# A change to a kernel

A Trainium2 kernel in raw Bass. Each change is traced through the code before it is run; then its result is given, and at the end why.

## The inputs

From the reference program:

~~~python
kernel_name = 'mk_flamingo_gated_d1_seqx_r8_9ce867'
~~~

The reference program's inputs, by name, type and shape:

~~~text
x: float32 [16, 64, 128]
ctx_1024: float32 [16, 64, 128]
mask_BxS2_bf0: bool [16, 64]
g_xattn: float32 [1]
g_ffn: float32 [1]
L0_xattn_Wq: float32 [128, 128]
L0_xattn_bq: float32 [128]
L0_xattn_Wkv: float32 [128, 256]
L0_xattn_bkv: float32 [256]
L0_xattn_Wout: float32 [128, 128]
L0_xattn_bout: float32 [128]
L0_ffn_router_w: float32 [128, 8]
L0_ffn_router_b: float32 [8]
L0_ffn_w_c_fc: float32 [8, 128, 512]
L0_ffn_b_c_fc: float32 [8, 1, 512]
L0_ffn_w_gate: float32 [8, 128, 512]
L0_ffn_b_gate: float32 [8, 1, 512]
L0_ffn_w_c_proj: float32 [8, 512, 128]
L0_ffn_b_c_proj: float32 [8, 1, 128]
~~~

## The kernel

This version passes the check below. Parts that the changes do not touch are left out, as marked.

~~~python
from contextlib import ExitStack
import concourse.bass as bass
from concourse import mybir
F32 = mybir.dt.float32
BF16 = mybir.dt.bfloat16
U8 = mybir.dt.uint8
U32 = mybir.dt.uint32
ALU = mybir.AluOpType
ACT = mybir.ActivationFunctionType
AX_X = mybir.AxisListType.X
EPS = 1e-5
MASKED = -1.0e30
LOAD_FACTOR = 1.2
TOP_K = 2
def gated_attention_moe(nc, x, ctx_in, mask, g_xattn, g_ffn, wq, bq, wkv, bkv, wout, bout,
                        router_w, router_b, w_fc, b_fc, w_gate, b_gate, w_proj, b_proj, out):
    B, T, C = x.shape
    E = router_w.shape[1]
    F = w_fc.shape[2]
    H = 16
    D = C // H
    CAP = int(LOAD_FACTOR * TOP_K * T // E)
    P = 2 * T
    NP = B // 2
    HALF = C // 2
    HH = H // 2
    FC = F // 128
    SLOTS = 2 * CAP
    PS = E * SLOTS
    ES = B * CAP
    GROUPS = [(0, 3), (3, 3), (6, 2)]
    GW = 3 * SLOTS
    SCALE = float(D) ** -0.5
    assert P == 128 and C == 128 and D == 8 and NP == 8 and E == 8
    with ExitStack() as stack:
        def sb(name, shape, dt=F32):
            return stack.enter_context(nc.sbuf_tensor(name, shape, dt))
        def ps(name, shape):
            return stack.enter_context(nc.psum_tensor(name, shape, F32))
        def sem(name):
            return stack.enter_context(nc.semaphore(name))
        x_sb = sb("x_sb", [P, NP, C])
        c_sb = sb("c_sb", [P, NP, C])
        xn = sb("xn", [P, NP, C])
        xnT = sb("xnT", [C, NP * P])
        cT = sb("cT", [C, NP * P])
        wq_sb = sb("wq_sb", [C, C])
        wkv_sb = sb("wkv_sb", [C, 2 * C])
        wout_sb = sb("wout_sb", [C, C])
        b_rows = sb("b_rows", [77, 128])
        bT = sb("bT", [128, 77])
        bq_sb, bk_sb, bv_sb = bT[:, 72:74], bT[:, 74:76], bT[:, 76:77]
        bout_bc = sb("bout_bc", [P, C])
        gx = sb("gx", [P, 1])
        gf = sb("gf", [P, 1])
        tgx = sb("tgx", [P, 1])
        tgf = sb("tgf", [P, 1])
        rw_sb = sb("rw_sb", [C, E])
        rb_bc = sb("rb_bc", [P, E])
        mask_nat = sb("mask_nat", [P, NP, T], U8)
        mask_u8 = sb("mask_u8", [64, NP, T], U8)
        penalty = sb("penalty", [64, NP, T], BF16)
        batch_row = sb("batch_row", [64, P], BF16)
        nmask = sb("nmask", [P, NP])
# ... lines 65 to 70 stand in the diff
        bfc_sb = bT[:, 0:E * FC].rearrange("p (e c) -> p e c", e=E)
        bg_sb = bT[:, E * FC:2 * E * FC].rearrange("p (e c) -> p e c", e=E)
        bp_sb = bT[:, 2 * E * FC:2 * E * FC + E]
        ident = sb("ident", [128, 128])
        hmask = sb("hmask", [P, HH])
        before = sb("before", [P, P], BF16)
        same = sb("same", [P, P], BF16)
        iota_e = sb("iota_e", [P, E])
        iota_s = sb("iota_s", [P, CAP])
        mhalf = sb("mhalf", [P, NP])
        stats = sb("stats", [P, NP, 6])
        mv = sb("mv", [P, NP, 2])
        veps = sb("veps", [P, NP])
        rstd = sb("rstd", [P, NP])
        stats2 = sb("stats2", [P, NP, 6])
# ... lines 86 to 109 stand in the diff
        idf = sb("idf", [P, 2, NP])
        oh = sb("oh", [P, 2, NP, E], BF16)
        pos0 = sb("pos0", [P, NP, E])
        pos1 = sb("pos1", [P, NP, E])
        slot = sb("slot", [P, NP, E])
        slotc = sb("slotc", [P, NP, E])
        dl = sb("dl", [P, NP])
        ex = sb("ex", [P, NP])
# ... lines 118 to 122 left out
        disp = sb("disp", [P, NP, PS])
        coll = sb("coll", [P, NP, PS])
        kflat = kbd[:, :, :].rearrange("p h x -> p (h x)")
        collT = kflat[:, 0:3 * NP * P].rearrange("p (g n t) -> p g n t", g=3, n=NP)
        oT = kflat[:, 3 * NP * P:3 * NP * (P + GW)].rearrange("p (g n w) -> p g n w", g=3, n=NP)
        xe = vbd[:, 0:E * NP * SLOTS].rearrange("p (e n s) -> p e n s", e=E, n=NP)
# ... lines 129 to 131 left out
        osl = sb("osl", [128, 2, 4, C])
        fin = c_sb
        pS = [ps(f"pS{r}", [128, 1024]) for r in range(2)]
        pT2 = ps("pT2", [128, 1024])
        p6 = ps("p6", [128, 512])
        p7 = ps("p7", [128, 512])
        BANKS = [pS[0][:, 0:512], pS[0][:, 512:1024], pS[1][:, 0:512], pS[1][:, 512:1024]]
# ... lines 139 to 142 left out
        ld_bias = sem("ld_bias")
        ld_gate = sem("ld_gate")
        ld_mask = sem("ld_mask")
        ld_wout = sem("ld_wout")
        ld_router = sem("ld_router")
        bT_ps = sem("bT_ps")
        bT_ready = sem("bT_ready")
        ld_exp = [sem(f"ld_exp{e}") for e in range(E)]
        st_out = sem("st_out")
        pool_chain = sem("pool_chain")
        dve_chain = sem("dve_chain")
        c_ident = sem("c_ident")
        c_head = sem("c_head")
# ... lines 156 to 161 stand in the diff
        xn_ready = sem("xn_ready")
        cT_ps = sem("cT_ps")
        cT_ready = sem("cT_ready")
        xT_ps = sem("xT_ps")
        xT_ready = sem("xT_ready")
# ... lines 167 to 182 stand in the diff
        aT_ready = sem("aT_ready")
        y_ps = sem("y_ps")
# ... lines 185 to 191 stand in the diff
        x2T_ready = sem("x2T_ready")
        lg_ps = sem("lg_ps")
        oh_ready = sem("oh_ready")
        pos_ps = sem("pos_ps")
        dl_ready = sem("dl_ready")
        ex_ready = sem("ex_ready")
        disp_ready = sem("disp_ready")
# ... lines 199 to 205 stand in the diff
        z_ready = sem("z_ready")
        f_ps = sem("f_ps")
        oT_ready = sem("oT_ready")
        cT2_ps = sem("cT2_ps")
        collT_ready = sem("collT_ready")
        os_ps = sem("os_ps")
        os_ready = sem("os_ready")
        yf_ps = sem("yf_ps")
# ... lines 214 to 217 left out
        XH = NP // 2
# ... lines 219 to 222 left out
            ins.then_inc(chain, 1)
            eng.wait_ge(chain, count[0])
        block = stack.enter_context(nc.Block())
        @block.sync
        def _(sp):
            for h in range(2):
                sp.dma_start(x_sb[:, h * XH:(h + 1) * XH, :], x_v[:, h * XH:(h + 1) * XH, :]).then_inc(ld_x, 16)
            sp.dma_start(wq_sb[:, :], wq).then_inc(ld_wq, 16)
# ... lines 231 to 241 stand in the diff
            sp.dma_start(gx[:, :], row(g_xattn).broadcast_to([P, 1])).then_inc(ld_gate, 16)
            sp.dma_start(gf[:, :], row(g_ffn).broadcast_to([P, 1])).then_inc(ld_gate, 16)
            sp.dma_start(rw_sb[:, :], router_w).then_inc(ld_router, 16)
            sp.dma_start(rb_bc[:, :], row(router_b).broadcast_to([P, E])).then_inc(ld_router, 16)
            for e in range(E):
                sp.dma_start(wfc_sb[:, e, :], w_fc[e]).then_inc(ld_exp[e], 16)
                sp.dma_start(wg_sb[:, e, :], w_gate[e]).then_inc(ld_exp[e], 16)
                sp.dma_start(wp_sb[:, e, :, :], w_proj[e].rearrange("(c p) o -> p c o", p=128)).then_inc(ld_exp[e], 16)
            for h in range(2):
                sp.wait_ge(fin_ready, h + 1)
                sp.dma_start(out_v[:, h * XH:(h + 1) * XH, :], fin[:, h * XH:(h + 1) * XH, :]).then_inc(st_out, 16)
            sp.wait_ge(st_out, 32)
        @block.gpsimd
        def _(pool):
            n = [0]
            g = nc.gpsimd
            def then(ins):
                link(pool, pool_chain, n, ins)
            then(g.memset(ident[:, :], 0.0))
            g.affine_select(out=ident[:, :], in_=ident[:, :], compare_op=ALU.not_equal, fill=1.0, base=0,
                            pattern=[[-1, 128]], channel_multiplier=1).then_inc(c_ident, 1)
            g.memset(mhalf[:, :], -0.5)
            then(g.memset(hmask[:, :], 1.0))
            for a in range(2):
                part = hmask[64 * a:64 * a + 64, :]
                then(g.affine_select(out=part, in_=part, compare_op=ALU.is_ge, fill=0.0, base=0,
# ... lines 268 to 335 stand in the diff
                cv = coll[q, :, :].rearrange("p n (e a s) -> p (n e) a s", a=2, s=CAP)[:, :, a, :]
                pv = pw[q, :, :].rearrange("p n e -> p (n e)").unsqueeze(2).broadcast_to([T, NP * E, CAP])
                g.tensor_tensor(cv, cv, pv, ALU.mult).then_inc(coll_ready, 1)
                pool.wait_ge(coll_ready, a + 1)
        @block.tensor
        def _(pe):
            mm = nc.tensor.matmul
            pe.wait_ge(c_ident, 1)
            for h in range(2):
                pe.wait_ge(ld_ctx, 16 * 2)
                for j in range(XH):
# ... lines 347 to 353 stand in the diff
            cTv = cT[:, :].rearrange("c (n a j) -> c a n j", a=2, j=T)
            for f in range(2):
                for a in range(2):
                    last = mm(BANKS[2 + f][64 * a:64 * a + 64, :], wkv_sb[:, HALF * f:HALF * f + HALF],
                              cTv[:, a], start=True, stop=True, tile_position=(0, 64 * a))
                last.then_inc(k_ps, 1)
            for h in range(2):
                pe.wait_ge(xn_ready, h + 1)
                for j in range(XH):
                    last = nc.tensor.transpose(pT2[:, 512 * h + 128 * j:512 * h + 128 * j + 128],
                                               xn[:, h * XH + j, :], ident[:, :])
                last.then_inc(xT_ps, 1)
            pe.wait_ge(bT_ready, 1)
            wv = wkv_sb[:, C:2 * C].rearrange("c (m s d) -> c s m d", s=2, d=D)
            for b in range(B):
                for s in range(2):
                    last = mm((p6, p7)[b // 8][64 * s:64 * s + 64, (b % 8) * 64:(b % 8) * 64 + 64],
                              cT[:, b * T:(b + 1) * T], wv[:, s], start=True, stop=True,
                              tile_position=(0, 64 * s))
                if b % 8 == 7:
                    last.then_inc(v_ps, 1)
            pe.wait_ge(xT_ready, 2)
            pe.wait_ge(ld_wq, 16)
            xTv = xnT[:, :].rearrange("c (n a j) -> c a n j", a=2, j=T)
            for f in range(2):
                for a in range(2):
                    last = mm(BANKS[f][64 * a:64 * a + 64, :], wq_sb[:, HALF * f:HALF * f + HALF],
                              xTv[:, a], start=True, stop=True, tile_position=(0, 64 * a))
# ... lines 382 to 401 stand in the diff
                    else:
                        pe.wait_ge(pT_ready, 2 * (p - 1) + h + 1)
# ... lines 404 to 416 stand in the diff
                        for r in range(4):
                            at = (2 * p + a) * 256 + 64 * r + 32 * q
                            m = 2 * r + q
# ... lines 420 to 472 stand in the diff
                    pe.wait_ge(ld_exp[e], 48)
                rhs = xe[:, e, :, :].rearrange("c n s -> c (n s)")
                mm(pS[m % 2][:, 0:ES], wfc_sb[:, e, 128 * c:128 * c + 128], rhs, start=True, stop=True)
                mm(pS[m % 2][:, 512:512 + ES], wg_sb[:, e, 128 * c:128 * c + 128], rhs,
                   start=True, stop=True).then_inc(hg_ps, 1)
            def down(m):
                e, c = divmod(m, FC)
# ... lines 480 to 482 left out
                last = mm(pT2[:, 0:ES], wp_sb[:, e, c, :], z[:, m % 3, :], start=(c == 0), stop=(c == FC - 1))
                if c == FC - 1:
                    last.then_inc(f_ps, 1)
            def turn_coll(i):
# ... lines 487 to 491 left out
                for j in range(4):
                    last = nc.tensor.transpose(pT2[0:w, 512 + 128 * j:512 + 128 * j + 128],
                                               coll[:, 4 * h + j, e0 * SLOTS:e0 * SLOTS + w], ident[:, :])
                last.then_inc(cT2_ps, 1)
            def turn_out(i):
# ... lines 497 to 503 left out
                for j in range(4):
                    last = nc.tensor.transpose(pT2[0:w, 512 + 128 * j:512 + 128 * j + 128],
                                               oT[:, gr, 4 * h + j, 0:w], ident[:, :])
                last.then_inc(os_ps, 1)
            def collect(i):
# ... lines 509 to 511 left out
                for j in range(4):
                    last = mm((p6, p7)[h][:, 128 * j:128 * j + 128], collT[0:w, gr, 4 * h + j, :],
                              osl[0:w, i % 2, j, :], start=(gr == 0 and j == 0), stop=(gr == 2),
                              skip_group_check=True)
                last.then_inc(yf_ps, 1)
# ... lines 517 to 534 left out
        def _(act):
            sc = nc.scalar
            for h in range(2):
                act.dma_start(c_sb[:, h * XH:(h + 1) * XH, :], c_v[:, h * XH:(h + 1) * XH, :]).then_inc(ld_ctx, 16)
            act.dma_start(wkv_sb[:, :], wkv).then_inc(ld_wkv, 16)
            for a in range(2):
                act.dma_start(mask_nat[64 * a:64 * a + 64, :, :],
                              mask.rearrange("(o n a) j -> o a n j", a=2, o=1)[:, a].broadcast_to([64, NP, T])
# ... lines 543 to 545 left out
            for h in range(2):
                act.wait_ge(cT_ps, h + 1)
                sc.activation(cT[:, 512 * h:512 * h + 512], pT2[:, 512 * h:512 * h + 512], ACT.Copy
                              ).then_inc(cT_ready, 1)
            act.wait_ge(bT_ps, 1)
            sc.activation(bT[:, :], p6[:, 0:77], ACT.Copy).then_inc(bT_ready, 1)
            act.wait_ge(bT_ready, 1)
            for f in range(2):
                act.wait_ge(k_ps, f + 1)
                sc.activation(ks[:, 512 * f:512 * f + 512], BANKS[2 + f], ACT.Identity,
# ... lines 556 to 564 stand in the diff
                dst = vbd[:, 2048 * t:2048 * t + 2048].rearrange("p (x w) -> p x w", w=64)
                for s in range(2):
                    for q in range(2):
                        at = 48 * q + 8 * s
                        sc.activation(dst[64 * s:64 * s + 64, :, at:at + 8], src[64 * s:64 * s + 64, :, q, :],
                                      ACT.Copy).then_inc(v_ready, 1)
            act.wait_ge(ld_gate, 48)
            sc.activation(tgx[:, :], gx[:, :], ACT.Tanh).then_inc(tg_ready, 1)
            sc.activation(tgf[:, :], gf[:, :], ACT.Tanh).then_inc(tg_ready, 1)
# ... lines 574 to 584 stand in the diff
                for h in range(2):
# ... lines 586 to 608 stand in the diff
                if m >= 2:
                    act.wait_ge(u_ready, m - 1)
                sc.activation(hs[:, m % 2, :], pS[m % 2][:, 0:ES], ACT.Identity,
                              bias=bfc_sb[:, e, c:c + 1]).then_inc(h_ready, 1)
            def silu(m):
                act.wait_ge(u_ready, m + 1)
                sc.activation(z[:, m % 3, :], hg[:, m % 2, :], ACT.Silu).then_inc(z_ready, 1)
            def expert_out(e):
# ... lines 617 to 619 left out
                sc.activation(oT[:, gr, :, k * SLOTS:(k + 1) * SLOTS],
                              pT2[:, 0:ES].rearrange("c (n s) -> c n s", n=NP), ACT.Identity,
                              bias=bp_sb[:, e:e + 1]).then_inc(oT_ready, 1)
# ... lines 623 to 631 left out
        def _(dve):
            v = nc.vector
            n = [0]
            def then(ins):
                link(dve, dve_chain, n, ins)
            def norm_stats(src, st, m_v, k):
                then(v.bn_stats(st[:, k, :], src[:, k, :]))
                return v.bn_aggr(m_v[:, k, :], st[:, k, :])
            for h in range(2):
                dve.wait_ge(ld_x, 32)
                for k in range(h * XH, (h + 1) * XH):
                    v.bn_stats(stats[:, k, :], x_sb[:, k, :]).then_inc(dve_chain, 1)
                n[0] += XH
                dve.wait_ge(dve_chain, n[0])
                for k in range(h * XH, (h + 1) * XH):
                    last = v.bn_aggr(mv[:, k, :], stats[:, k, :])
                    if k < (h + 1) * XH - 1:
                        last.then_inc(dve_chain, 1)
                        n[0] += 1
                last.then_inc(var_ready, 1)
            for h in range(2):
                dve.wait_ge(rstd_ready, h + 1)
                for k in range(h * XH, (h + 1) * XH):
                    last = v.tensor_scalar(xn[:, k, :], x_sb[:, k, :], mv[:, k, 0:1], rstd[:, k:k + 1],
                                           ALU.subtract, ALU.mult)
                last.then_inc(xn_ready, 1)
            then(v.memset(penalty[:, :, :], 0.0))
            dve.wait_ge(ld_mask, 64)
# ... lines 660 to 697 stand in the diff
                    dve.wait_ge(tg_ready, 2)
                dve.wait_ge(y_ps, p + 1)
# ... lines 700 to 733 stand in the diff
                                idf[:, k, :].unsqueeze(2).broadcast_to([P, NP, E]), ALU.is_equal
                                ).then_inc(oh_ready, 1)
            v.tensor_tensor(dl[:, :], mx[:, :, 1], mx[:, :, 0], ALU.subtract).then_inc(dl_ready, 1)
            dve.wait_ge(pos_ps, 1)
            dve.wait_ge(oh_ready, 2)
            cnt = [p6[:, k * NP * E:(k + 1) * NP * E].rearrange("p (n e) -> p n e", n=NP) for k in range(2)]
            v.scalar_tensor_tensor(out=pos0[:, :, :].rearrange("p n e -> p (n e)"), in0=p6[:, 0:NP * E], scalar=1.0,
                                   in1=oh[:, 0, :, :].rearrange("p n e -> p (n e)"),
                                   op0=ALU.add, op1=ALU.mult).then_inc(dve_chain, 1)
            v.scalar_tensor_tensor(out=pos1[:, :, :].rearrange("p n e -> p (n e)"), in0=p6[:, NP * E:2 * NP * E],
                                   scalar=1.0, in1=oh[:, 1, :, :].rearrange("p n e -> p (n e)"),
                                   op0=ALU.add, op1=ALU.mult).then_inc(dve_chain, 1)
# ... lines 746 to 758 stand in the diff
            then(v.tensor_tensor(pr[:, 1, :], ex[:, :], pr[:, 0, :], ALU.mult))
            for k, w in ((0, pw0), (1, pw1)):
                then(v.tensor_tensor(w[:, :, :], oh[:, k, :, :],
# ... lines 762 to 768 stand in the diff
                v.tensor_tensor(cv, slotc[q, :, :].rearrange("p n e -> p (n e)").unsqueeze(2)
                                .broadcast_to([T, NP * E, CAP]),
                                iota_s[q, :].unsqueeze(1).broadcast_to([T, NP * E, CAP]), ALU.is_equal
                                ).then_inc(slot_ready, 1)
            def gate(m):
                e, c = divmod(m, FC)
                dve.wait_ge(h_ready, m + 1)
                if m >= 2:
                    dve.wait_ge(z_ready, m - 1)
                v.scalar_tensor_tensor(out=hg[:, m % 2, :], in0=pS[m % 2][:, 512:512 + ES],
                                       scalar=bg_sb[:, e, c:c + 1], in1=hs[:, m % 2, :],
                                       op0=ALU.add, op1=ALU.mult).then_inc(u_ready, 1)
            def coll_out(i):
# ... lines 782 to 784 left out
                v.tensor_copy(collT[0:w, gr, 4 * h:4 * h + 4, :].rearrange("s n t -> s (n t)"),
                              pT2[0:w, 512:1024]).then_inc(collT_ready, 1)
            def slots_out(i):
# ... lines 788 to 792 left out
                v.tensor_copy(osl[0:w, i % 2, :, :].rearrange("s n c -> s (n c)"),
                              pT2[0:w, 512:1024]).then_inc(os_ready, 1)
# ... lines 795 to 804 left out
            for h in range(2):
                dve.wait_ge(yf_ps, 5 + h)
                v.scalar_tensor_tensor(out=fin[:, 4 * h:4 * h + 4, :].rearrange("p n c -> p (n c)"),
                                       in0=(p6, p7)[h][:, :], scalar=tgf[:, 0:1],
                                       in1=x2[:, 4 * h:4 * h + 4, :].rearrange("p n c -> p (n c)"),
                                       op0=ALU.mult, op1=ALU.add).then_inc(fin_ready, 1)
# ... lines 811 to 815 left out
def kernel(**inputs):
# ... lines 817 to 826 left out
    for i, (shape, dtype) in enumerate(_OUTS):
# ... lines 828 to 833 left out
~~~

## The check

Each version is built for the chip and then run in the instruction-level simulator with its race detector on. The run must end, and the outputs must be finite and agree with the reference within bounds. A version can fail by a data race, a semaphore race, a deadlock, NaN or inf, wrong values, a read of memory that it has not written, or a refusal by the build. The simulator fills memory that was never written with NaN and refuses most reads of bytes that still belong to an earlier tile. The race detector takes semaphore waits and drains, with what follows from them, as order. Queue order serves between TensorE's matmuls and transposes, except in the row-tile case below; on another engine it does not order a compute instruction's write after an earlier compute instruction's read, whatever the distance. It also counts as data races, when nothing orders them, two engines on one PSUM bank and 32-partition quadrant, reads included; two matmuls from different row tiles of one tiling mode into one bank and quadrant; and two Pool instructions in which different Q7 cores both read or both write the same 16 partitions, the cores being counted from each operand's start partition. A wait on an engine's compute instruction covers its earlier compute instructions. Most reads of SBUF or PSUM bytes last written under another tensor's name are refused, padding included.

## Change 1, to the kernel above

~~~diff
--- before.py
+++ after.py
@@ -65,6 +65,7 @@
         live = sb("live", [P, NP])
         rlive = sb("rlive", [P, NP])
         nanfix = sb("nanfix", [P, NP])
+        xt = sb("xt", [P, NP, C])
         wfc_sb = sb("wfc_sb", [C, E, F])
         wg_sb = sb("wg_sb", [C, E, F])
         wp_sb = sb("wp_sb", [128, E, FC, C])
@@ -86,24 +87,23 @@
         mv2 = sb("mv2", [P, NP, 2])
         veps2 = sb("veps2", [P, NP])
         rstd2 = sb("rstd2", [P, NP])
-        qs = sb("qs", [P, 2, NP * T])
         ks = sb("ks", [P, 2 * NP * T])
         kbd = sb("kbd", [P, HH, 2 * NP * T])
-        qbd = sb("qbd", [P, 2, 2, 2, T])
+        qbd = sb("qbd", [P, 2, NP, 2, T])
         vbd = sb("vbd", [P, B * HH * 32])
         pm = sb("pm", [P, 2, H, T])
-        pn = sb("pn", [P, 2, H, T])
         negmax = sb("negmax", [P, NP, H])
-        ssum = sb("ssum", [P, NP, H])
-        rsum = sb("rsum", [P, NP, H])
-        rsn = sb("rsn", [P, NP, H])
+        ones_q = sb("ones_q", [P, 2, 32])
+        rden = sb("rden", [C, 2, P])
+        bvm = sb("bvm", [C, P])
+        bias_y = sb("bias_y", [P, C])
         pT = sb("pT", [P, 2, HH * P])
         aT = sb("aT", [C, 2, P])
         tb = sb("tb", [P, C])
         xb = sb("xb", [P, NP, C])
         x2 = sb("x2", [P, NP, C])
         xn2 = xn
-        xn2T = sb("xn2T", [C, NP * P])
+        xn2T = sb("xn2T", [C, 2, P])
         lg = sb("lg", [P, NP, E])
         mx = sb("mx", [P, NP, 8])
         ix = sb("ix", [P, NP, 8], U32)
@@ -156,6 +156,7 @@
         c_pair = sem("c_pair")
         c_route = sem("c_route")
         c_zero = sem("c_zero")
+        c_quarter = sem("c_quarter")
         pen_ready = sem("pen_ready")
         var_ready = sem("var_ready")
         rstd_ready = sem("rstd_ready")
@@ -167,16 +168,23 @@
         k_ps = sem("k_ps")
         k_ready = sem("k_ready")
         q_ps = sem("q_ps")
-        q_ready = sem("q_ready")
         v_ps = sem("v_ps")
         v_ready = sem("v_ready")
-        kbd_ready = sem("kbd_ready")
+        kbd_ready_act = sem("kbd_ready_act")
+        kbd_ready_dve = sem("kbd_ready_dve")
         qbd_ready = sem("qbd_ready")
         s_ps = sem("s_ps")
         shifted = sem("shifted")
         exped = sem("exped")
-        rs_ready = sem("rs_ready")
-        normed = sem("normed")
+        bvm_ready = sem("bvm_ready")
+        bvy_ps = sem("bvy_ps")
+        bias_y_ready = sem("bias_y_ready")
+        nan_ready = sem("nan_ready")
+        lg_read = sem("lg_read")
+        x2_stats = sem("x2_stats")
+        disp_zero = sem("disp_zero")
+        xe_ready_act = sem("xe_ready_act")
+        xe_ready_dve = sem("xe_ready_dve")
         pT_ps = sem("pT_ps")
         pT_ready = sem("pT_ready")
         o_ps = sem("o_ps")
@@ -185,7 +193,6 @@
         x2_ready = sem("x2_ready")
         xb_ready = sem("xb_ready")
         tg_ready = sem("tg_ready")
-        var2_ready = sem("var2_ready")
         rstd2_ready = sem("rstd2_ready")
         xn2_ready = sem("xn2_ready")
         x2T_ps = sem("x2T_ps")
@@ -199,7 +206,6 @@
         slot_ready = sem("slot_ready")
         coll_ready = sem("coll_ready")
         xe_ps = sem("xe_ps")
-        xe_ready = sem("xe_ready")
         hg_ps = sem("hg_ps")
         h_ready = sem("h_ready")
         u_ready = sem("u_ready")
@@ -231,11 +237,10 @@
             sp.dma_start(b_rows[0:32, :], b_fc.rearrange("e o (c p) -> (e o c) p", p=128)).then_inc(ld_bias, 16)
             sp.dma_start(b_rows[32:64, :], b_gate.rearrange("e o (c p) -> (e o c) p", p=128)).then_inc(ld_bias, 16)
             sp.dma_start(b_rows[64:72, :], b_proj.rearrange("e o c -> (e o) c")).then_inc(ld_bias, 16)
-            for a in range(2):
-                sp.dma_start(b_rows[72:74, HALF * a:HALF * a + HALF],
-                             bq.rearrange("(f r) -> f r", f=2)).then_inc(ld_bias, 16)
-                sp.dma_start(b_rows[74:76, HALF * a:HALF * a + HALF],
-                             bkv[0:C].rearrange("(f r) -> f r", f=2)).then_inc(ld_bias, 16)
+            for at, vec in ((72, bq), (74, bkv[0:C])):
+                sp.dma_start(b_rows[at:at + 2, :].rearrange("f (a r) -> f a r", a=2),
+                             vec.rearrange("(f a r) -> f a r", f=2, a=1).broadcast_to([2, 2, HALF])
+                             ).then_inc(ld_bias, 16)
             sp.dma_start(b_rows[76:77, :], row(bkv[C:2 * C])).then_inc(ld_bias, 16)
             sp.dma_start(wout_sb[:, :], wout).then_inc(ld_wout, 16)
             sp.dma_start(bout_bc[:, :], row(bout).broadcast_to([P, C])).then_inc(ld_gate, 16)
@@ -268,68 +273,53 @@
                                      pattern=[[-D, HH]], channel_multiplier=1))
                 then(g.affine_select(out=part, in_=part, compare_op=ALU.is_ge, fill=0.0, base=D - 1,
                                      pattern=[[D, HH]], channel_multiplier=-1))
-            g.memset(vbd[:, 0:2048], 0.0).then_inc(c_head, 1)
+            g.memset(mhalf[:, :], -0.5).then_inc(c_head, 1)
             for h in range(2):
                 lo, hi = h * XH, (h + 1) * XH
                 pool.wait_ge(var_ready, h + 1)
                 then(g.tensor_scalar(veps[:, lo:hi], mv[:, lo:hi, 1], EPS, None, ALU.add))
                 g.tensor_tensor(rstd[:, lo:hi], veps[:, lo:hi], mhalf[:, lo:hi], ALU.pow).then_inc(rstd_ready, 1)
-            g.memset(vbd[:, 2048:4096], 0.0).then_inc(c_zero, 1)
-            then(g.memset(qbd[:, :, :, :, :], 0.0))
+            g.memset(qbd[:, :, :, :, :], 0.0).then_inc(c_zero, 1)
+            g.memset(vbd[:, :], 0.0).then_inc(c_zero, 1)
             then(g.memset(batch_row[:, :], 0.0))
             g.memset(batch_row[0:1, 0:T], 1.0).then_inc(c_pair, 1)
             pool.wait_ge(c_pair, 1)
             g.memset(batch_row[32:33, T:P], 1.0).then_inc(c_pair, 1)
             pool.wait_ge(c_pair, 2)
-            pool.wait_ge(k_ready, 2)
-            for h in range(6, 8):
-                g.tensor_scalar(kbd[:, h, :], ks[:, :], hmask[:, h:h + 1], None, ALU.mult).then_inc(kbd_ready, 1)
-            def queries(p):
-                if p >= 2:
-                    pool.wait_ge(s_ps, p - 1)
-                for a in range(2):
-                    g.tensor_copy(qbd[64 * a:64 * a + 64, p % 2, :, a, :],
-                                  qs[64 * a:64 * a + 64, :, p * T:(p + 1) * T]).then_inc(qbd_ready, 1)
-                    pool.wait_ge(qbd_ready, 2 * p + a + 1)
-            pool.wait_ge(q_ready, 2)
-            queries(0)
-            queries(1)
+            then(g.memset(ones_q[:, :, :], 0.0))
+            for i, (a, q) in enumerate(((0, 0), (0, 1), (1, 0), (1, 1))):
+                at = 16 * q + 8 * a
+                g.memset(ones_q[64 * a:64 * a + 64, q, at:at + 8], 1.0).then_inc(c_quarter, 1)
+                pool.wait_ge(c_quarter, i + 1)
+            pool.wait_ge(nan_ready, 1)
+            then(g.tensor_tensor(xt[:, :, :], x_sb[:, :, :], nanfix[:, :].unsqueeze(2).broadcast_to([P, NP, C]),
+                                 ALU.add))
+            then(g.memset(before[:, :], 1.0))
+            then(g.affine_select(out=before[:, :], in_=before[:, :], compare_op=ALU.is_gt, fill=0.0,
+                                 base=0, pattern=[[1, P]], channel_multiplier=-1))
+            g.memset(before[0:T, T:P], 0.0).then_inc(c_route, 1)
+            pool.wait_ge(c_route, 1)
+            then(g.memset(same[:, :], 1.0))
+            g.memset(same[0:T, T:P], 0.0).then_inc(c_route, 1)
+            pool.wait_ge(c_route, 2)
+            g.memset(same[T:P, 0:T], 0.0).then_inc(c_route, 1)
+            pool.wait_ge(c_route, 3)
+            g.iota(iota_e[:, :], [[1, E]], base=0, channel_multiplier=0,
+                   allow_small_or_imprecise_dtypes=True).then_inc(c_route, 1)
+            g.iota(iota_s[:, :], [[1, CAP]], base=1, channel_multiplier=0,
+                   allow_small_or_imprecise_dtypes=True).then_inc(c_route, 1)
+            pool.wait_ge(bias_y_ready, 1)
             pool.wait_ge(tg_ready, 1)
-            pool.wait_ge(ld_gate, 48)
-            then(g.tensor_scalar(tb[:, :], bout_bc[:, :], tgx[:, 0:1], None, ALU.mult))
-            g.tensor_tensor(xb[:, :, :], x_sb[:, :, :], tb[:, :].unsqueeze(1).broadcast_to([P, NP, C]),
+            then(g.tensor_scalar(tb[:, :], bias_y[:, :], tgx[:, 0:1], None, ALU.mult))
+            g.tensor_tensor(xb[:, :, :], xt[:, :, :], tb[:, :].unsqueeze(1).broadcast_to([P, NP, C]),
                             ALU.add).then_inc(xb_ready, 1)
+            g.memset(disp[:, :, :], 0.0).then_inc(disp_zero, 1)
+            g.memset(coll[:, :, :], 0.0).then_inc(disp_zero, 1)
             for p in range(NP):
-                pool.wait_ge(rs_ready, p + 1)
-                if p >= 2:
-                    pool.wait_ge(pT_ps, 2 * (p - 1))
-                g.tensor_tensor(pn[:, p % 2, :, :], pm[:, p % 2, :, :],
-                                rsn[:, p, :].unsqueeze(2).broadcast_to([P, H, T]), ALU.mult).then_inc(normed, 1)
-                if p + 2 < NP:
-                    queries(p + 2)
-                if p == 0:
-                    then(g.memset(before[:, :], 1.0))
-                    then(g.affine_select(out=before[:, :], in_=before[:, :], compare_op=ALU.is_gt, fill=0.0,
-                                         base=0, pattern=[[1, P]], channel_multiplier=-1))
-                    g.memset(before[0:T, T:P], 0.0).then_inc(c_route, 1)
-                    pool.wait_ge(c_route, 1)
-                    then(g.memset(same[:, :], 1.0))
-                    g.memset(same[0:T, T:P], 0.0).then_inc(c_route, 1)
-                    pool.wait_ge(c_route, 2)
-                    g.memset(same[T:P, 0:T], 0.0).then_inc(c_route, 1)
-                    pool.wait_ge(c_route, 3)
-                if p == 1:
-                    g.iota(iota_e[:, :], [[1, E]], base=0, channel_multiplier=0,
-                           allow_small_or_imprecise_dtypes=True).then_inc(c_route, 1)
-                    g.iota(iota_s[:, :], [[1, CAP]], base=1, channel_multiplier=0,
-                           allow_small_or_imprecise_dtypes=True).then_inc(c_route, 1)
-                if p == 2:
-                    g.memset(disp[:, :, :], 0.0).then_inc(c_route, 1)
-                if p == 4:
-                    g.memset(coll[:, :, :], 0.0).then_inc(c_zero, 1)
-            pool.wait_ge(var2_ready, 1)
-            then(g.tensor_scalar(veps2[:, :], mv2[:, :, 1], EPS, None, ALU.add))
-            g.tensor_tensor(rstd2[:, :], veps2[:, :], mhalf[:, :], ALU.pow).then_inc(rstd2_ready, 1)
+                pool.wait_ge(x2_stats, p + 1)
+                then(g.tensor_scalar(veps2[:, p:p + 1], mv2[:, p, 1:2], EPS, None, ALU.add))
+                g.tensor_tensor(rstd2[:, p:p + 1], veps2[:, p:p + 1], mhalf[:, p:p + 1],
+                                ALU.pow).then_inc(rstd2_ready, 1)
             for a in range(2):
                 pool.wait_ge(slot_ready, a + 1)
                 q = slice(64 * a, 64 * a + 64)
@@ -347,7 +337,7 @@
                     last = nc.tensor.transpose(pT2[:, 512 * h + 128 * j:512 * h + 128 * j + 128],
                                                c_sb[:, h * XH + j, :], ident[:, :])
                 last.then_inc(cT_ps, 1)
-            pe.wait_ge(ld_bias, 16 * 8)
+            pe.wait_ge(ld_bias, 16 * 6)
             nc.tensor.transpose(p6[:, 0:77], b_rows[:, :], ident[0:77, 0:77]).then_inc(bT_ps, 1)
             pe.wait_ge(cT_ready, 2)
             pe.wait_ge(ld_wkv, 16)
@@ -382,20 +372,17 @@
                 last.then_inc(q_ps, 1)
             kv = kbd[:, :, :].rearrange("p h (f n j) -> p f n h j", f=2, n=NP)
             def scores(p):
-                if p < 2:
-                    pe.wait_ge((q_ready, k_ready)[p], 2)
-                else:
+                if p >= 2:
                     pe.wait_ge(shifted, p - 1)
-                pe.wait_ge(qbd_ready, 2 * (p + 1))
                 for f in range(2):
                     bank = pS[p % 2][:, 512 * f:512 * f + 512]
                     mm(bank, batch_row[:, :], penalty[:, p, :].unsqueeze(1).broadcast_to([64, HH, T]),
                        start=True, stop=False)
-                    last = mm(bank, qbd[:, p % 2, f, :, :].rearrange("p a i -> p (a i)"), kv[:, f, p],
+                    last = mm(bank, qbd[:, f, p, :, :].rearrange("p a i -> p (a i)"), kv[:, f, p],
                               start=False, stop=True)
                 last.then_inc(s_ps, 1)
             def transpose_probs(p):
-                pe.wait_ge(normed, p + 1)
+                pe.wait_ge(exped, p + 1)
                 for h in range(2):
                     if p == 0:
                         pe.wait_ge(xT_ready, 2)
@@ -404,13 +391,11 @@
                     for m in range(4 * h, 4 * h + 4):
                         last = nc.tensor.transpose(
                             pT2[:, 128 * m:128 * m + 128],
-                            pn[:, p % 2, 2 * m:2 * m + 2, :].rearrange("p h j -> p (h j)"), ident[:, :])
+                            pm[:, p % 2, 2 * m:2 * m + 2, :].rearrange("p h j -> p (h j)"), ident[:, :])
                     last.then_inc(pT_ps, 1)
             def weighted_values(p):
                 pe.wait_ge(pT_ready, 2 * (p + 1))
-                if p == 0:
-                    pe.wait_ge(v_ready, 8)
-                else:
+                if p >= 1:
                     pe.wait_ge(aT_ready, p)
                 for a in range(2):
                     for q in range(2):
@@ -420,53 +405,68 @@
                             last = mm(p6[32 * r:32 * r + 32, a * T:(a + 1) * T], vbd[:, at:at + 32],
                                       pT[:, p % 2, m * 128 + a * T:m * 128 + (a + 1) * T],
                                       start=(q == 0), stop=(q == 1), tile_position=(0, 32 * r))
+                for q in range(2):
+                    for r in range(4):
+                        m = 2 * r + q
+                        last = mm(p6[32 * r:32 * r + 32, P:2 * P], ones_q[:, q, :],
+                                  pT[:, p % 2, m * 128:m * 128 + 128],
+                                  start=(q == 0), stop=(q == 1), tile_position=(0, 32 * r))
                 last.then_inc(o_ps, 1)
+            def turn_x2(p):
+                pe.wait_ge(xn2_ready, p + 1)
+                nc.tensor.transpose(p7[:, C:C + P], xn2[:, p, :], ident[:, :]).then_inc(x2T_ps, 1)
+            def logits(p):
+                pe.wait_ge(x2T_ready, p + 1)
+                mm(p7[:, 2 * C:2 * C + E], xn2T[:, p % 2, :], rw_sb[:, :], start=True, stop=True).then_inc(lg_ps, 1)
             def project(p):
                 pe.wait_ge(aT_ready, p + 1)
                 if p >= 1:
-                    pe.wait_ge(x2_ready, p)
+                    pe.wait_ge(lg_read, p)
                 mm(p7[:, 0:C], aT[:, p % 2, :], wout_sb[:, :], start=True, stop=True).then_inc(y_ps, 1)
             pe.wait_ge(c_pair, 2)
             pe.wait_ge(pen_ready, 2)
-            pe.wait_ge(kbd_ready, 8)
+            pe.wait_ge(qbd_ready, 4)
+            pe.wait_ge(kbd_ready_act, 3)
+            pe.wait_ge(kbd_ready_dve, 5)
+            scores(0)
+            scores(1)
+            pe.wait_ge(v_ready, 8)
+            pe.wait_ge(bvm_ready, 1)
             pe.wait_ge(ld_wout, 16)
-            scores(0)
-            for p in range(NP + 2):
-                if p + 1 < NP:
+            mm(p7[:, 0:C], bvm[:, :], wout_sb[:, :], start=True, stop=True).then_inc(bvy_ps, 1)
+            pe.wait_ge(c_quarter, 4)
+            pe.wait_ge(ld_router, 32)
+            for p in range(NP + 4):
+                if 1 <= p < NP - 1:
                     scores(p + 1)
-                if p >= 2:
+                if p >= 4:
+                    turn_x2(p - 4)
+                if 2 <= p < NP + 2:
                     weighted_values(p - 2)
                 if 1 <= p <= NP:
                     transpose_probs(p - 1)
-                if p >= 2:
-                    project(p - 2)
-            for n in range(NP):
-                pe.wait_ge(xn2_ready, n + 1)
-                last = nc.tensor.transpose(pT2[:, 128 * n:128 * n + 128], xn2[:, n, :], ident[:, :])
-                if n % 4 == 3:
-                    last.then_inc(x2T_ps, 1)
-            pe.wait_ge(ld_router, 32)
-            pe.wait_ge(x2_ready, NP)
-            for n in range(NP):
-                if n % 4 == 0:
-                    pe.wait_ge(x2T_ready, n // 4 + 1)
-                last = mm(p7[:, n * E:(n + 1) * E], xn2T[:, n * P:(n + 1) * P], rw_sb[:, :], start=True, stop=True)
-            last.then_inc(lg_ps, 1)
+                if p >= 4:
+                    logits(p - 4)
+                if 3 <= p < NP + 3:
+                    if p == 3:
+                        pe.wait_ge(bias_y_ready, 1)
+                    project(p - 3)
             pe.wait_ge(oh_ready, 2)
-            pe.wait_ge(c_route, 6)
+            pe.wait_ge(c_route, 5)
             ohf = [oh[:, k, :, :].rearrange("p n e -> p (n e)") for k in range(2)]
             mm(p6[:, 0:NP * E], before[:, :], ohf[0], start=True, stop=True)
             mm(p6[:, NP * E:2 * NP * E], before[:, :], ohf[1], start=True, stop=False)
             mm(p6[:, NP * E:2 * NP * E], same[:, :], ohf[0], start=False, stop=True).then_inc(pos_ps, 1)
-            pe.wait_ge(disp_ready, 2)
             for n in range(NP):
+                pe.wait_ge(disp_ready, 2 * (n // 4 + 1))
                 if n >= 4:
-                    pe.wait_ge(xe_ready, n - 3)
+                    pe.wait_ge((xe_ready_act, xe_ready_dve)[n % 2], n // 2 - 1)
                 mm(BANKS[n % 4][:, 0:PS], xn2[:, n, :], disp[:, n, :], start=True, stop=True).then_inc(xe_ps, 1)
             def up(m):
                 e, c = divmod(m, FC)
                 if m < 2:
-                    pe.wait_ge(xe_ready, NP)
+                    pe.wait_ge(xe_ready_act, NP // 2)
+                    pe.wait_ge(xe_ready_dve, NP // 2)
                 else:
                     pe.wait_ge(u_ready, m - 1)
                 if c == 0:
@@ -556,9 +556,9 @@
                               bias=bk_sb[:, f:f + 1]).then_inc(k_ready, 1)
             act.wait_ge(c_head, 1)
             act.wait_ge(k_ready, 2)
-            for h in range(4, 6):
-                sc.activation(kbd[:, h, :], ks[:, :], ACT.Copy, scale=hmask[:, h:h + 1]).then_inc(kbd_ready, 1)
-            act.wait_ge(c_zero, 1)
+            for h in range(5, 8):
+                sc.activation(kbd[:, h, :], ks[:, :], ACT.Copy, scale=hmask[:, h:h + 1]).then_inc(kbd_ready_act, 1)
+            act.wait_ge(c_zero, 2)
             for t in range(2):
                 act.wait_ge(v_ps, t + 1)
                 src = (p6, p7)[t][:, :].rearrange("p (x q d) -> p x q d", q=2, d=D)
@@ -574,11 +574,9 @@
             def exps(p):
                 act.wait_ge(shifted, p + 1)
                 sc.activation(pm[:, p % 2, :, :], pm[:, p % 2, :, :], ACT.Exp).then_inc(exped, 1)
-            def attention_out(p):
-                act.wait_ge(o_ps, p + 1)
-                if p >= 2:
-                    act.wait_ge(y_ps, p - 1)
-                sc.activation(aT[:, p % 2, :], p6[:, 0:P], ACT.Identity, bias=bv_sb[:, 0:1]).then_inc(aT_ready, 1)
+            def x2T_out(p):
+                act.wait_ge(x2T_ps, p + 1)
+                sc.activation(xn2T[:, p % 2, :], p7[:, C:C + P], ACT.Copy).then_inc(x2T_ready, 1)
             def probs_out(p):
                 if p >= 2:
                     act.wait_ge(o_ps, p - 1)
@@ -586,23 +584,19 @@
                     act.wait_ge(pT_ps, 2 * p + h + 1)
                     sc.activation(pT[:, p % 2, 512 * h:512 * h + 512], pT2[:, 512 * h:512 * h + 512],
                                   ACT.Copy).then_inc(pT_ready, 1)
-            for p in range(NP + 2):
+            for p in range(NP + 4):
                 if p < NP:
                     exps(p)
-                if p >= 2:
-                    attention_out(p - 2)
+                if p >= 4:
+                    x2T_out(p - 4)
                 if 1 <= p <= NP:
                     probs_out(p - 1)
-            for h in range(2):
-                act.wait_ge(x2T_ps, h + 1)
-                sc.activation(xn2T[:, 512 * h:512 * h + 512], pT2[:, 512 * h:512 * h + 512], ACT.Copy
-                              ).then_inc(x2T_ready, 1)
             act.wait_ge(dl_ready, 1)
             sc.activation(ex[:, :], dl[:, :], ACT.Exp).then_inc(ex_ready, 1)
-            for n in range(NP):
+            for n in range(0, NP, 2):
                 act.wait_ge(xe_ps, n + 1)
                 sc.activation(xe[:, :, n, :], BANKS[n % 4][:, 0:PS].rearrange("c (e s) -> c e s", e=E),
-                              ACT.Copy).then_inc(xe_ready, 1)
+                              ACT.Copy).then_inc(xe_ready_act, 1)
             def hidden(m):
                 e, c = divmod(m, FC)
                 act.wait_ge(hg_ps, m + 1)
@@ -660,38 +654,55 @@
             for a in range(2):
                 v.tensor_scalar(penalty[32 * a:32 * a + 1, :, :], mask_u8[32 * a:32 * a + 1, :, :], MASKED, None,
                                 ALU.mult).then_inc(pen_ready, 1)
+            for h in range(2):
+                dve.wait_ge(xT_ps, h + 1)
+                v.tensor_copy(xnT[:, 512 * h:512 * h + 512], pT2[:, 512 * h:512 * h + 512]).then_inc(xT_ready, 1)
+            dve.wait_ge(c_head, 1)
+            dve.wait_ge(k_ready, 2)
+            for h in range(0, 5):
+                v.tensor_scalar(kbd[:, h, :], ks[:, :], hmask[:, h:h + 1], None, ALU.mult
+                                ).then_inc(kbd_ready_dve, 1)
+            dve.wait_ge(bT_ready, 1)
+            dve.wait_ge(c_zero, 1)
+            for f in range(2):
+                dve.wait_ge(q_ps, f + 1)
+                for a in range(2):
+                    q = slice(64 * a, 64 * a + 64)
+                    v.tensor_scalar(qbd[q, f, :, a, :], BANKS[f][q, :].rearrange("p (n i) -> p n i", n=NP),
+                                    bq_sb[q, f:f + 1], SCALE, ALU.add, ALU.mult).then_inc(qbd_ready, 1)
+            v.tensor_copy(bvm[:, :], bv_sb.broadcast_to([C, P])).then_inc(bvm_ready, 1)
             then(v.tensor_reduce(nmask[:, :], mask_nat[:, :, :], AX_X, ALU.add))
             then(v.tensor_scalar(live[:, :], nmask[:, :], -1.0, float(T), ALU.mult, ALU.add))
             then(v.reciprocal(rlive[:, :], live[:, :]))
             then(v.tensor_tensor(nmask[:, :], live[:, :], rlive[:, :], ALU.mult))
-            then(v.tensor_tensor(live[:, :], nmask[:, :], nmask[:, :], ALU.subtract))
-            then(v.tensor_scalar(nanfix[:, :], live[:, :], 1.0, None, ALU.add))
-            for h in range(2):
-                dve.wait_ge(xT_ps, h + 1)
-                v.tensor_copy(xnT[:, 512 * h:512 * h + 512], pT2[:, 512 * h:512 * h + 512]).then_inc(xT_ready, 1)
-            dve.wait_ge(c_head, 1)
-            dve.wait_ge(k_ready, 2)
-            for h in range(0, 4):
-                v.tensor_scalar(kbd[:, h, :], ks[:, :], hmask[:, h:h + 1], None, ALU.mult).then_inc(kbd_ready, 1)
-            dve.wait_ge(bT_ready, 1)
-            for f in range(2):
-                dve.wait_ge(q_ps, f + 1)
-                v.tensor_scalar(qs[:, f, :], BANKS[f], bq_sb[:, f:f + 1], SCALE, ALU.add, ALU.mult
-                                ).then_inc(q_ready, 1)
+            v.tensor_tensor(nanfix[:, :], nmask[:, :], nmask[:, :], ALU.subtract).then_inc(nan_ready, 1)
             def shift(p):
                 dve.wait_ge(s_ps, p + 1)
                 sv = pS[p % 2][:, :].rearrange("p (h j) -> p h j", h=H)
                 then(v.tensor_reduce(negmax[:, p, :], sv, AX_X, ALU.max, negate=True))
                 if p >= 2:
-                    dve.wait_ge(normed, p - 1)
+                    dve.wait_ge(pT_ps, 2 * (p - 1))
                 v.tensor_tensor(pm[:, p % 2, :, :], sv, negmax[:, p, :].unsqueeze(2).broadcast_to([P, H, T]),
                                 ALU.add).then_inc(shifted, 1)
-            def sums(p):
-                dve.wait_ge(exped, p + 1)
-                then(v.tensor_reduce(ssum[:, p, :], pm[:, p % 2, :, :], AX_X, ALU.add))
-                then(v.reciprocal(rsum[:, p, :], ssum[:, p, :]))
-                v.tensor_scalar(rsn[:, p, :], rsum[:, p, :], nanfix[:, p:p + 1], None, ALU.mult
-                                ).then_inc(rs_ready, 1)
+            def attention_out(p):
+                dve.wait_ge(o_ps, p + 1)
+                then(v.reciprocal(rden[:, p % 2, :], p6[:, P:2 * P]))
+                if p >= 2:
+                    dve.wait_ge(y_ps, p - 1)
+                v.tensor_tensor(aT[:, p % 2, :], p6[:, 0:P], rden[:, p % 2, :], ALU.mult).then_inc(aT_ready, 1)
+            def normalise(p):
+                dve.wait_ge(rstd2_ready, p + 1)
+                v.tensor_scalar(xn2[:, p, :], x2[:, p, :], mv2[:, p, 0:1], rstd2[:, p:p + 1],
+                                ALU.subtract, ALU.mult).then_inc(xn2_ready, 1)
+            def best(p):
+                if p == 0:
+                    dve.wait_ge(ld_router, 32)
+                dve.wait_ge(lg_ps, p + 1)
+                v.tensor_tensor(lg[:, p, :], p7[:, 2 * C:2 * C + E], rb_bc[:, :], ALU.add).then_inc(lg_read, 1)
+                dve.wait_ge(lg_read, p + 1)
+                then(v.max(mx[:, p, :], lg[:, p, :]))
+                v.max_index(ix[:, p, :], mx[:, p, :], lg[:, p, :]).then_inc(dve_chain, 1)
+                n[0] += 1
             def residual(p):
                 if p == 0:
                     dve.wait_ge(xb_ready, 1)
@@ -700,34 +711,24 @@
                 v.scalar_tensor_tensor(out=x2[:, p, :], in0=p7[:, 0:C], scalar=tgx[:, 0:1], in1=xb[:, p, :],
                                        op0=ALU.mult, op1=ALU.add).then_inc(x2_ready, 1)
                 dve.wait_ge(x2_ready, p + 1)
-                last = norm_stats(x2, stats2, mv2, p)
-                if p == NP - 1:
-                    last.then_inc(var2_ready, 1)
-                else:
-                    then(last)
-            for p in range(NP + 2):
+                norm_stats(x2, stats2, mv2, p).then_inc(x2_stats, 1)
+            for p in range(NP + 4):
                 if p < NP:
                     shift(p)
-                if 1 <= p <= NP:
-                    sums(p - 1)
-                if p >= 2:
-                    residual(p - 2)
-            dve.wait_ge(rstd2_ready, 1)
-            for k in range(NP):
-                v.tensor_scalar(xn2[:, k, :], x2[:, k, :], mv2[:, k, 0:1], rstd2[:, k:k + 1],
-                                ALU.subtract, ALU.mult).then_inc(xn2_ready, 1)
-            dve.wait_ge(lg_ps, 1)
-            dve.wait_ge(c_route, 6)
-            then(v.tensor_tensor(lg[:, :, :], p7[:, 0:NP * E].rearrange("p (n e) -> p n e", n=NP),
-                                 rb_bc[:, :].unsqueeze(1).broadcast_to([P, NP, E]), ALU.add))
-            for k in range(NP):
-                v.max(mx[:, k, :], lg[:, k, :]).then_inc(dve_chain, 1)
-            n[0] += NP
+                if p == 1:
+                    dve.wait_ge(bvy_ps, 1)
+                    dve.wait_ge(ld_gate, 48)
+                    v.tensor_tensor(bias_y[:, :], p7[:, 0:C], bout_bc[:, :], ALU.add).then_inc(bias_y_ready, 1)
+                if p >= 4:
+                    normalise(p - 4)
+                if 2 <= p < NP + 2:
+                    attention_out(p - 2)
+                if p >= 4:
+                    best(p - 4)
+                if 3 <= p < NP + 3:
+                    residual(p - 3)
             dve.wait_ge(dve_chain, n[0])
-            for k in range(NP):
-                v.max_index(ix[:, k, :], mx[:, k, :], lg[:, k, :]).then_inc(dve_chain, 1)
-            n[0] += NP
-            dve.wait_ge(dve_chain, n[0])
+            dve.wait_ge(c_route, 5)
             then(v.tensor_copy(idf[:, :, :].rearrange("p k n -> p n k"), ix[:, :, 0:2]))
             for k in range(2):
                 v.tensor_tensor(oh[:, k, :, :], iota_e[:, :].unsqueeze(1).broadcast_to([P, NP, E]),
@@ -746,13 +747,20 @@
             n[0] += 2
             dve.wait_ge(dve_chain, n[0])
             then(v.tensor_tensor(slot[:, :, :], pos0[:, :, :], pos1[:, :, :], ALU.add))
-            for a in range(2):
-                q = slice(64 * a, 64 * a + 64)
-                dvw = disp[q, :, :].rearrange("p n (e a s) -> p (n e) a s", a=2, s=CAP)[:, :, a, :]
-                v.tensor_tensor(dvw, slot[q, :, :].rearrange("p n e -> p (n e)").unsqueeze(2)
-                                .broadcast_to([T, NP * E, CAP]),
-                                iota_s[q, :].unsqueeze(1).broadcast_to([T, NP * E, CAP]), ALU.is_equal
-                                ).then_inc(disp_ready, 1)
+            dve.wait_ge(disp_zero, 2)
+            for h in range(2):
+                for a in range(2):
+                    q = slice(64 * a, 64 * a + 64)
+                    dvw = disp[q, h * XH:h * XH + XH, :].rearrange("p n (e a s) -> p (n e) a s", a=2, s=CAP)
+                    v.tensor_tensor(dvw[:, :, a, :],
+                                    slot[q, h * XH:h * XH + XH, :].rearrange("p n e -> p (n e)").unsqueeze(2)
+                                    .broadcast_to([T, XH * E, CAP]),
+                                    iota_s[q, :].unsqueeze(1).broadcast_to([T, XH * E, CAP]), ALU.is_equal
+                                    ).then_inc(disp_ready, 1)
+            for i in range(1, NP, 2):
+                dve.wait_ge(xe_ps, i + 1)
+                v.tensor_copy(xe[:, :, i, :], BANKS[i % 4][:, 0:PS].rearrange("c (e s) -> c e s", e=E)
+                              ).then_inc(xe_ready_dve, 1)
             dve.wait_ge(ex_ready, 1)
             then(v.tensor_scalar(den[:, :], ex[:, :], 1.0, None, ALU.add))
             then(v.reciprocal(pr[:, 0, :], den[:, :]))
@@ -762,7 +770,6 @@
                                      pr[:, k, :].unsqueeze(2).broadcast_to([P, NP, E]), ALU.mult))
             then(v.tensor_tensor(pw[:, :, :], pw0[:, :, :], pw1[:, :, :], ALU.add))
             then(v.tensor_scalar(slotc[:, :, :], slot[:, :, :], float(CAP), None, ALU.min))
-            dve.wait_ge(c_zero, 2)
             for a in range(2):
                 q = slice(64 * a, 64 * a + 64)
                 cv = coll[q, :, :].rearrange("p n (e a s) -> p (n e) a s", a=2, s=CAP)[:, :, a, :]
~~~

### Trace

1. Hunks in order.
- Buffers: `xt`, `ones_q`, `rden`, `bvm`, `bias_y` are new; `qs`, `pn`, `ssum`, `rsum`, `rsn` go; `qbd` grows to all eight pairs; `xn2T` shrinks to two slots.
- Semaphores: `kbd_ready` and `xe_ready` split by engine; new ones cover nan, bias, logits, stats and zeroing.
- SP: four half-row bias DMAs become two.
- Pool: probability normalising and query copies leave; `ones_q`, `xt` and per-pair `rstd2` arrive.
- PE: denominators by `ones_q` into p6[:, 128:256]; x2 transposes and logits in p7 inside the loop.
- ACT: `kbd` heads 5..7, `x2T_out`, even `xe`.
- DVE: `qbd`, `bvm`, `attention_out`, `normalise`, `best`, halved `disp`, odd `xe`.

2. Space per partition. Added: 4096 (xt) + 6144 (qbd) + 256 + 1024 + 512 + 512 = 12544 bytes. Removed: 4096 + 8192 + 1536 + 3072 = 16896. It shrinks.

3. Bias DMAs. The destination is `b_rows[at:at+2, :]` seen as [2,2,64]; the source is [2,1,64] broadcast to [2,2,64]. Each half of row 72+f holds bq[64f:64f+64], as before. DMAs on `ld_bias`: 3+2+1 = 6, and PE waits `16 * 6`. The counts agree.

4. Early Pool work. `mhalf` is now filled a second time, with the same value, after waited links; the `pow` follows a waited `veps`. `c_head` comes after the hmask links. `c_zero` reaches 1 at qbd and 2 at vbd, both from Pool; DVE waits 1 to write qbd and ACT waits 2 to write vbd. Could the `ones_q` quarter writes at partition 64 clash across Q7 cores with the full memset? The memset is linked, and each quarter is followed by `pool.wait_ge(c_quarter, i + 1)`. Closed. The Trainium skill warns that consecutive Pool instructions are no barrier between cores; the later `coll` multiply starting at partition 64 follows `slot_ready`, which DVE raises after `disp_zero` 2.

5. `qbd`. DVE writes `qbd[q, f, :, a, :]`, [64,8,64], from `BANKS[f][q, :]` with a bias scalar at the same partitions; the other halves keep the zeros of the memset. `scores` reads `qbd[:, f, p]` as 128 columns after `qbd_ready` 4. That wait also ends the q reads of pS[0]. The k reads of pS[1] ended before `kbd_ready_act` 3. Heads 5,6,7 give 3 and 0..4 give 5.

6. Value bias. `bvm` holds bv in every column, so bvm.T @ wout is bv@wout on every row; DVE adds bout after `ld_gate` 48. With probabilities summing to one this equals adding bv before projection. PE writes p7 after `v_ready` 8, so ACT has finished reading p7. `project(0)` waits `bias_y_ready`. `nanfix` is now nmask-nmask, 0 for a live row, and is added to x in `xt` rather than multiplied in; the values agree.

7. Denominators. For m=2r+q, `ones_q` selects columns 16q+8a for partition half a, matching vbd's offset of 32q plus 16q+8s. The q=0 matmul starts and q=1 adds, so all 32 channels of each quadrant get a sum. Does start=True on columns 128:256 spoil the numerators? By the Trainium skill's PSUM page it clears bits, not data, and the numerator groups have finished in that quadrant. All numerator and denominator matmuls use K=128, so no row tiles differ. Every shifted row contains exp(0)=1, so no zero divides.

8. `attention_out(p)`: reciprocal linked, then multiply. Slot p%2 of `rden`: is the rewrite ordered after the read two pairs back? `o_ps` p+1 follows PE's wait `aT_ready` p. Yes. `aT`'s slot waits `y_ps` p-1. PE's next p6 write waits `aT_ready`.

9. `pm` and `pT`. `shift(2)` waits `pT_ps` 2, both halves of transpose 0. `probs_out(2)` waits `o_ps` 1, and that increment sits on the final ones matmul, covering the vbd ones.

10. The p7 bank, iteration 4 by hand. `turn_x2(0)` waits `xn2_ready` 1; DVE raises it after residual(0), which read p7. ACT then reads columns 128:256, while DVE touches p6. `logits(0)` waits `x2T_ready` 1. `best(0)` waits `lg_ps` 1. `project(1)` waits `lg_read` 1. `residual(1)` waits `y_ps` 2. Each p7 access is handed on by a wait. Iteration 11 has normalise(7), turn_x2(7), x2T_out(7), logits(7), best(7) only, same chain. `xn2T` slot reuse: x2T_out(2) follows turn_x2(2), behind logits(0) on PE.

11. Deadlock, early trips. Pool needs `nan_ready`, which follows DVE's qbd; that needs only `c_zero` 1, already given. `bvy_ps` needs v_ready and bvm_ready, neither of which waits for shift(0). In trip 1 PE issues scores(2) on `shifted` 1 and transpose 0 on `exped` 1. In trip 4 DVE's shift(4) needs `s_ps` 5 and `pT_ps` 6, both from PE trip 3. normalise(0) needs Pool's `rstd2`, from `x2_stats` 1 in DVE trip 3. ACT's exps(4) precedes x2T_out(0) but needs only that shift. DVE's attention_out(2) needs weighted_values(2), issued before logits(0). No cycle. Last scores: p=6 issues scores(7). Trips to 11 close all eight pairs.

12. Router tail. `c_route` increments: 3 memsets and 2 iotas, 5; both waits ask 5. `best` finishes max linked, and index increments `dve_chain` before the final wait. `disp_ready` climbs 2 per half, and PE asks 2 for n<4, then 4. The halves merge (n e) legally: PS=304=8·38.

13. `xe` split. n=4 waits act 1 (n=0), n=5 dve 1, n=6 act 2, n=7 dve 2. Each bank's reader is the right engine. `up(0)` waits 4 of each before reusing pS and reading `xe`. vbd's former readers precede `oh_ready`.

14. Operands: `best` uses 8 elements; each DVE op has at most one PSUM input; Pool reads SBUF only. Some waits in turn_coll and collect are left out; the last p7 reader, best(7), precedes `oh_ready`.

15. Weighing. No printed line leaves a hazard open. The riskiest new access is the three-engine sharing of p7, closed by `pe.wait_ge(lg_read, p)` together with the waits on `x2T_ready` and `xn2_ready`. The forecast is a pass.

Verdict before the run: it passes the check (chance of passing: 89 in 100).

### Result

The version passed the check.

## Why change 1 passed

A near version failed with a data race:

~~~text
RaceCondition: Single-core race (core 0)
READ(tgx) without proper synchronization with prior op WRITE(tgx) which is Activation instruction #24, but this READ is only synchronized with Activation instructions through #23.
Prior Instruction I-1012 : ACT Activation wait:S[ld_gate]>=48 out=[dt.float32@tgx_set:[[1, 128], [1, 1]]] in=[dt.float32@gx_set:[[1, 128], [1, 1]], 0, 1, 0] func=ActivationFunctionType.Tanh  update:S[tg_ready]++1
[cut]
~~~

From that version to this one:

~~~diff
--- before.py
+++ after.py
@@ -169,5 +169,4 @@
         k_ready = sem("k_ready")
         q_ps = sem("q_ps")
-        q_ready = sem("q_ready")
         v_ps = sem("v_ps")
         v_ready = sem("v_ready")
@@ -311,4 +310,5 @@
                    allow_small_or_imprecise_dtypes=True).then_inc(c_route, 1)
             pool.wait_ge(bias_y_ready, 1)
+            pool.wait_ge(tg_ready, 1)
             then(g.tensor_scalar(tb[:, :], bias_y[:, :], tgx[:, 0:1], None, ALU.mult))
             g.tensor_tensor(xb[:, :, :], xt[:, :, :], tb[:, :].unsqueeze(1).broadcast_to([P, NP, C]),
~~~

Most exposed is Pool's `tb` line, whose input this change moves from `bout_bc` to `bias_y`. It still reads `tgx`, which ACT writes by Tanh. The new `pool.wait_ge(bias_y_ready, 1)` looks sufficient but stops one ACT instruction short: `bias_y` follows `bvy_ps`, PE issues that matmul after `v_ready` 8, and ACT raises `v_ready` in the value copies that stand just before the two Tanh lines. So the chain covers ACT through its last value copy, and not the Tanh.

The near version lacked `pool.wait_ge(tg_ready, 1)` there. Its message says the READ of `tgx` is synchronized through Activation #23, while the write is #24, which raises `tg_ready`. #23 is likely that last copy. The message names only the write I-1012; the read is likely the `tb` instruction, the Pool read that the added wait precedes. The dropped `q_ready` semaphore in the same diff has no part.

The rule comes from the check as stated: a wait on an engine's compute instruction covers it and the engine's earlier compute instructions, not later ones. The other new hand-overs hold too: p7 by `lg_read`, `x2T_ready` and `xn2_ready`, p6 by `aT_ready`, and the pm slots by `pT_ps`.

On a chip. No chip run of this version is shown, and a pass in the simulator leaves that open.

The trace in hindsight. The forecast was right. Steps 8 to 10 closed the p6, pm and p7 hand-overs, and their counts recompute.

Step 6 follows `bias_y` through `v_ready` but never tests Pool's read of `tgx`; no step names `pool.wait_ge(tg_ready, 1)`, the line the near version lacked.

Step 11 is false in "that needs only `c_zero` 1": before qbd, DVE also waits `c_head` 1, `k_ready` 2, `bT_ready` 1 and `q_ps`. Of these Pool supplies `c_head`, and before them DVE waits `rstd_ready`, also from Pool; both are given earlier, so no cycle follows.

Step 14 notes left-out waits in turn_coll and collect; the pass settles that doubt for the simulator only.

To carry over. When a consumer's input is rerouted through a new semaphore chain, find the last instruction of each producing engine that the chain covers; an operand written one instruction later, like `tgx`, still needs a wait that covers it.
